# A change to a kernel

A Trainium2 kernel in raw Bass for eight cores. Each change is traced through the code before it is run; then its result is given, and at the end why.

## The inputs

From the reference program:

~~~python
kernel_name = 'mk_seq_postln_d1_jaxref_1024_b1b399'
~~~

The reference program's inputs, by name, type and shape, before any split over the cores:

~~~text
L0_attn_x: float32 [4, 4096, 1024]
L0_attn_ln1_g: float32 [1024]
L0_attn_ln1_b: float32 [1024]
L0_attn_wq: float32 [1024, 1024]
L0_attn_wk: float32 [1024, 1024]
L0_attn_wv: float32 [1024, 1024]
L0_attn_wo: float32 [1024, 1024]
L0_attn_bo: float32 [1024]
L0_attn_ln2_g: float32 [1024]
L0_attn_ln2_b: float32 [1024]
L0_attn_w_ff1: float32 [1024, 4096]
L0_attn_b_ff1: float32 [4096]
L0_attn_w_ff2: float32 [4096, 1024]
L0_attn_b_ff2: float32 [1024]
L0_attn_w_d: float32 [1024, 1024]
L0_attn_b_d: float32 [1024]
L0_ffn_w_gate: int32 [3072, 1024]
L0_ffn_w_up: int32 [3072, 1024]
L0_ffn_w_down: int32 [1024, 3072]
~~~

## The kernel

This version passes the check below. Parts that the changes do not touch are left out, as marked.

~~~python
import numpy as np
import ml_dtypes
from contextlib import ExitStack
import concourse.bass as bass
import concourse.mybir as mybir
from concourse.bass_utils import run_bass_kernel_spmd
F32 = mybir.dt.float32
BF16 = mybir.dt.bfloat16
I32 = mybir.dt.int32
AF = mybir.ActivationFunctionType
ALU = mybir.AluOpType
AX = mybir.AxisListType
BF = ml_dtypes.bfloat16
D = 1024
# ... lines 15 to 18 left out
KB = 1024
# ... lines 20 to 32 left out
    def at(self, event):
        return self, self.value[event]
# ... lines 35 to 38 left out
    def wait_ge(self, sig, value):
        if self.passed.get(sig.name, 0) < value:
            self.passed[sig.name] = value
            self.e.wait_ge(sig.sem, value)
def build_nc():
# ... lines 44 to 47 left out
    wq_d = nc.dram_tensor("wq", [128, 8192], F32, kind="ExternalInput")
    wv_d = nc.dram_tensor("wv", [128, 8192], F32, kind="ExternalInput")
    wo_d = nc.dram_tensor("wo", [128, 8192], F32, kind="ExternalInput")
    f1_d = nc.dram_tensor("wff1", [4 * 128, 8192], F32, kind="ExternalInput")
    f2_d = nc.dram_tensor("wff2", [4 * 128, 8192], F32, kind="ExternalInput")
    wd_d = nc.dram_tensor("wdd", [128, 8192], F32, kind="ExternalInput")
    wg_d = nc.dram_tensor("wgT", [3 * 128, 8192], BF16, kind="ExternalInput")
    wu_d = nc.dram_tensor("wuT", [3 * 128, 8192], BF16, kind="ExternalInput")
    wn_d = nc.dram_tensor("wdT", [3 * 128, 8192], BF16, kind="ExternalInput")
    bias_d = nc.dram_tensor("bias", [3 * 128, D], F32, kind="ExternalInput")
# ... lines 58 to 61 left out
    def at(name, cols, dtype, off):
        return nc.alloc_sbuf_tensor_at(name, [128, cols], dtype, offset=base + off)
    oR, oT, oS3, oS4, oS0, oS1, oS2, oG, oXA, oBI, oM = [
# ... lines 65 to 74 left out
    S = {k: at("S%d" % k, 8192, BF16, o)
         for k, o in ((0, oS0), (1, oS1), (2, oS2), (3, oS3), (4, oS4))}
    HT = [at("HT%d" % k, 4096, BF16, oG + 8 * KB * k) for k in range(2)]
    CT = at("CT", 2048, BF16, oXA)
    xh2 = at("xh2", 8192, BF16, oS0)
    GB = [at("GB%d" % k, 4096, BF16, oG + 8 * KB * k) for k in range(2)]
    qn = at("qn", 2048, BF16, oXA)
    Sbc = at("Sbc", 1024, F32, oXA + 4 * KB)
# ... lines 83 to 91 stand in the diff
    qc = at("qc", 1024, F32, oS2 + 12 * KB)
    ED = at("ED", 1024, F32, oS0)
    CC = at("CC", 1024, F32, oS0 + 4 * KB)
    WX = at("WX", 6144, BF16, oXA)
    WG = [at("WG%d" % k, 4096, BF16, o) for k, o in enumerate((oS4, oS1))]
    WU = [at("WU%d" % k, 4096, BF16, o + 8 * KB) for k, o in enumerate((oS4, oS1))]
    WN = [at("WN%d" % k, 4096, BF16, o) for k, o in enumerate((oS0 + 8 * KB, oS3))]
# ... lines 99 to 107 left out
    P = [PS[:, k * 1024:(k + 1) * 1024] for k in range(4)]
    def bank(b, k=1):
        return PS[:, b * 512:(b + k) * 512]
    ident = pv[:, 66:130].bitcast(BF16)
    b1col = lambda c: b1b[:, c:c + 1]
    pcol = lambda o, c: pv[:, o + c:o + c + 1]
    G1, G2, B2, BF1, B1, CEPS = 0, 8, 16, 24, 56, 64
    lcol = lambda L, k: ln[:, 24 * (L % 8) + k:24 * (L % 8) + k + 1]
    MU, VAR, NM, RS, SH, TMP = 12, 13, 14, 15, 16, 17
# ... lines 117 to 133 left out
    wk4 = S[0][:, :].rearrange("p (q c n) -> p q c n", q=4, c=8)
    gs = lambda c, hf: T[:, c * 2048 + hf * 1024:c * 2048 + hf * 1024 + 512]
# ... lines 136 to 142 stand in the diff
    UNITS = [(k, k // 4, k % 4) for k in range(8)]
    PRODS = [(k, q, m) for k in range(8) for q in range(2) for m in range(2)]
    bM1, bM3, bM4, bM5, bM2, bM7, bM6 = 2, 3, 4, 5, 6, 6, 7
    def tok(p, j, l):
        o = p * 1024 + l * 512
        return T[:, :].rearrange("p (c n) -> p c n", c=8)[:, 4 * j:4 * j + 4, o:o + 512]
# ... lines 149 to 154 left out
        return (WG, WU)[m][k % 2][:, :].rearrange("p (c n) -> p c n", c=8)[
            :, 4 * j:4 * j + 4, o:o + 128]
# ... lines 157 to 162 stand in the diff
        i, l = hc // 2, t // 4
        return gview(k)[:, i, hc % 2, l ^ i, (t % 4) * 128:(t % 4) * 128 + 128]
    two = lambda a: a.rearrange("p (x n) -> p x n", x=2)
# ... lines 166 to 198 left out
    cwpair = {0: (0, 1), 1: (2, 0), 2: (1, 2), 3: (0, 1)}
    prot = [1, 3, 2, 0]
# ... lines 201 to 225 stand in the diff
        return Signal(nc, es, "d_" + name, events, 16)
    d_pv, d_ones, d_bo, d_bf2, d_bd = [dsig(k) for k in ("pv", "ones", "bo", "bf2", "bd")]
    d_xa = [dsig("xa%d" % k, (k, k + 8)) for k in range(8)]
# ... lines 229 to 237 stand in the diff
    d_xu = {k: dsig("xu%d" % k, (8 + k,)) for k in (2, 3)}
    d_xt = [dsig("xt%d" % k, range(12 + k, 32, 4)) for k in range(4)]
    d_qt = [dsig("qt%d" % k, range(16 + k, 28, 2)) for k in range(2)] + \
        [dsig("qt%d" % k, (26 + k,)) for k in range(2, 6)]
    d_row = [dsig("row%d" % i, ("xc", "h2", "x3")) for i in range(16)]
# ... lines 243 to 262 left out
    v_ct = sig("v_ct", range(8))
    v_cw = sig("v_cw", (1, 3, 5, 7))
# ... lines 265 to 271 stand in the diff
    p_s_order = v_r.events
# ... lines 273 to 281 stand in the diff
    LTALL = [72 + t for t in range(6)]
    a_ln, a_rs = sig("a_ln", list(range(48)) + list(range(64, 72)) + LTALL + [78]), \
# ... lines 284 to 291 left out
    a_sh = sig("a_sh", list(range(32, 48)) + list(range(64, 72)) + LTALL)
# ... lines 293 to 304 stand in the diff
    a_t = sig("a_t", ["nm", "sq", "lv", "rs", "sh", "y"])
# ... lines 306 to 313 stand in the diff
    p_kq, p_k = sig("p_kq", KQ), sig("p_k", range(4, 32))
# ... lines 315 to 318 left out
    p_bw = sig("p_bw", (0,))
# ... lines 320 to 331 stand in the diff
        if u == 0:
# ... lines 333 to 340 left out
    def tensor_program(e):
        pe = Engine(e)
        free = {}
        def take(*banks):
            for b in banks:
                if b in free:
                    pe.wait_ge(*free[b])
        trb = [0]
        def transpose_tile(j):
            for hb in range(2):
# ... lines 351 to 356 left out
                for k in range(4):
                    c = 4 * hb + k
                    mm = e.transpose(pb[:, k * 128:(k + 1) * 128],
# ... lines 360 to 435 left out
        def ctx(h):
# ... lines 437 to 440 left out
            for ec in range(2):
                for c in range(8):
                    pe.wait_ge(*v_gs.at((c, hf)))
                    w = c * 1024 + h * 256 + ec * 128
                    mm = e.matmul(bank(b)[:, ec * 256:ec * 256 + 256], S[0][:, w:w + 128],
# ... lines 446 to 448 left out
        def cw(h):
            for dc in range(2):
# ... lines 451 to 454 left out
                for ec in range(2):
                    k = 2 * h + ec
                    for hf in range(2):
                        mm = e.matmul(
# ... lines 459 to 464 left out
        def attn(i):
# ... lines 466 to 468 left out
            for m in range(8):
                pe.wait_ge(*cw_ready(m))
                for hf in range(2):
                    mm = e.matmul(
                        P[pr][:, hf * 512:(hf + 1) * 512],
                        QT[:, m * 2048 + i * 128:m * 2048 + i * 128 + 128],
                        S[1][:, m * 1024 + hf * 512:m * 1024 + hf * 512 + 512],
                        start=(m == 0), stop=(m == 7))
# ... lines 477 to 490 stand in the diff
            free[b] = a_ge.at((n, hc))
        def second(n, tile, ws, wt):
            pr = spair[n, tile]
            take(2 * pr, 2 * pr + 1)
            pe.wait_ge(*w_in(wt))
            for hc in range(8):
                pe.wait_ge(*(a_ge.at((n, hc)) if n < 16 else v_g.at((n - 16, hc))))
                for hf in range(2):
                    mm = e.matmul(
                        P[pr][:, hf * 512:(hf + 1) * 512],
                        GB[n % 2][:, hc * 512 + tile * 128:hc * 512 + tile * 128 + 128],
                        S[ws][:, hc * 1024 + hf * 512:hc * 1024 + hf * 512 + 512],
                        start=(hc == 0), stop=(hc == 7))
            mm.then_inc(*p_s((n, tile)))
            free[2 * pr] = free[2 * pr + 1] = v_r.at((n, tile))
        def wd_tile(i):
            pr = wpair[i]
            take(2 * pr, 2 * pr + 1)
            pe.wait_ge(*w_in("wd"))
            pe.wait_ge(*d_x2[i % 3].at(i))
            for c in range(8):
                for hf in range(2):
                    mm = e.matmul(
                        P[pr][:, hf * 512:(hf + 1) * 512], x2T_of(i)[:, c * 128:c * 128 + 128],
                        S[4][:, c * 1024 + hf * 512:c * 1024 + hf * 512 + 512],
                        start=(c == 0), stop=(c == 7))
            mm.then_inc(*p_w(i))
            free[2 * pr] = free[2 * pr + 1] = v_u.at(i)
        fk = [0]
        def gated(n, hc, sw, wt, done, freed):
            t = n % 4
            b = frot[fk[0] % 4]
            fk[0] += 1
            take(b)
            pe.wait_ge(*w_in(wt))
            for j in range(4 * t, 4 * t + 4):
                pe.wait_ge(*d_row[j].at("x3"))
            for c in range(8):
                mm = e.matmul(
                    bank(b), S[sw][:, c * 1024 + hc * 128:c * 1024 + hc * 128 + 128],
                    T[:, c * 2048 + t * 512:c * 2048 + t * 512 + 512],
                    start=(c == 0), stop=(c == 7))
            mm.then_inc(*done((n, hc)))
            free[b] = freed.at((n, hc))
        def prod(b, lhs, rhs, start=True, stop=True):
            for c in range(4):
                mm = e.matmul(bank(b), lhs[:, c, :], rhs[:, c, :],
                              start=start and c == 0, stop=stop and c == 3)
            return mm
# ... lines 540 to 552 stand in the diff
                free[0] = free[1] = v_r.at((n, tile))
        def down(f):
            if f[0] == "b":
                half_second(*f[1:])
# ... lines 557 to 561 left out
            for hc in range(4):
                for hf in range(2):
                    mm = e.matmul(bank(hf), gtile(k, hc, t),
                                  WN[k % 2][:, hc * 1024 + hf * 512:hc * 1024 + hf * 512 + 512],
# ... lines 566 to 571 stand in the diff
            behind3, behind6 = fillers(k, q, m)
            pe.wait_ge(*g_w.at(u))
            take(bM5)
            prod(bM5, wsum(m, q, 3), tok(p, 1, 1))
            take(bM2)
            prod(bM2, wsum(m, q, 2), tok(p, 0, 0)).then_inc(*p_m(u + ("Q",)))
            take(bM4)
            pe.wait_ge(*v_t.at((p, 21)))
# ... lines 580 to 650 left out
        for i in range(28, 32):
            q_tile(i)
            if i == 29:
# ... lines 654 to 656 left out
                for hf in range(2):
                    mm = e.matmul(P[2][:, hf * 512:(hf + 1) * 512], ones[:, :],
# ... lines 659 to 675 left out
        for i in range(16):
# ... lines 677 to 699 stand in the diff
                gated(n + 1, hc, 1, "wu0", p_up, v_g)
            for tile in range(4):
                second(16 + n, tile, 3, "wn0")
        for u in PRODS:
# ... lines 704 to 707 left out
    def vector_program(e):
        ve = Engine(e)
# ... lines 710 to 727 left out
        def newton(L):
            mu, v, h, y, z, sh = [lcol(L, k) for k in (MU, VAR, NM, RS, TMP, SH)]
            hi, yi = h.bitcast(I32), y.bitcast(I32)
            ve.wait_ge(*v_ag.at(L))
            e.tensor_scalar(h, v, EPS, 0.5, ALU.add, ALU.mult).then_inc(*v_nt((L, 0)))
            ve.wait_ge(*v_nt.at((L, 0)))
            e.tensor_scalar(yi, hi, 1, None, ALU.logical_shift_right).then_inc(*v_nt((L, 1)))
            ve.wait_ge(*v_nt.at((L, 1)))
            e.tensor_scalar(yi, yi, -1.0, RSQ, ALU.mult, ALU.add).then_inc(*v_nt((L, 2)))
            for k in range(3):
                ve.wait_ge(*v_nt.at((L, 2 + 2 * k)))
                e.tensor_scalar(z, y, h, y, ALU.mult, ALU.mult).then_inc(*v_nt((L, 3 + 2 * k)))
                ve.wait_ge(*v_nt.at((L, 3 + 2 * k)))
                e.tensor_scalar(y, z, -1.5, y, ALU.add, ALU.mult).then_inc(*v_nt((L, 4 + 2 * k)))
            ve.wait_ge(*v_nt.at((L, 8)))
            e.tensor_scalar(sh, mu, y, -1.0, ALU.mult, ALU.mult).then_inc(*v_nt((L, 9)))
# ... lines 744 to 847 left out
        def down(f):
# ... lines 849 to 855 left out
            if k in (0, 4):
                ve.wait_ge(*v_r.at((16 + i // 4, i % 4)))
            else:
                ve.wait_ge(*v_r.at(("u", k - 1, t)))
            if k == 7 and (t == 6 or t in ASTAT):
                if t < 6:
                    ve.wait_ge(*a_y.at(t))
                e.scalar_tensor_tensor(
                    rrow(i), bank(b, 2), S127 * S127, rrow(i), ALU.mult, ALU.add,
                    accum_out=l4[:, 24:25] if t == 6 else lcol(72 + t, 0)).then_inc(*v_r(f))
# ... lines 866 to 871 stand in the diff
            ve.wait_ge(*p_m.at(u + ("1",)))
            ve.wait_ge(*a_q.at(u))
            if m:
                ve.wait_ge(*a_m.at((k, q, 1)))
            elif (k, q) != (0, 0):
# ... lines 877 to 885 left out
            e.tensor_tensor(CC[:, :], bank(bM3, 2), qc[:, :], ALU.add).then_inc(*v_m(u + ("C",)))
            down(behind3)
            ve.wait_ge(*v_m.at(u + ("D",)))
            e.tensor_tensor(ED[:, :], ED[:, :], bank(bM1, 2), ALU.add).then_inc(*v_m(u + ("S",)))
            ve.wait_ge(*p_m.at(u + ("6",)))
            ve.wait_ge(*v_m.at(u + ("S",)))
            e.tensor_tensor(ED[:, :], ED[:, :], bank(bM7, 2), ALU.add).then_inc(*v_m(u + ("F",)))
            if u == (7, 1, 1):
                gv = gview(7)[:, :, 1, 0, :]
# ... lines 895 to 897 left out
        def token_sum(p, x):
            B = lambda j, l: tok(p, j, l)
# ... lines 900 to 905 left out
            e.tensor_tensor(out, in0, in1, op).then_inc(*v_t((p, x)))
        def second(n, tile):
            i = 4 * (n % 4) + tile
            src = P[spair[n, tile]][:, :]
# ... lines 910 to 919 stand in the diff
            ve.wait_ge(*g_xd.at(i))
            ve.wait_ge(*a_x2.at(i))
# ... lines 922 to 929 stand in the diff
            src = dst if n == 0 else slh(8 * n + hc)
# ... lines 931 to 937 stand in the diff
            r15 = rrow(15)
            for k in range(4):
                r = r15[:, k * 256:(k + 1) * 256]
                ve.wait_ge(*p_lt.at(k))
                ve.wait_ge(*v_r.at(("u", 6, 7)))
                e.scalar_tensor_tensor(r, bank(LASTB[k])[:, 0:256], S127 * S127, r,
                                       ALU.mult, ALU.add).then_inc(*v_lt(k))
# ... lines 945 to 1017 left out
        for j in range(4, 8):
            ve.wait_ge(*d_row[j].at("h2"))
# ... lines 1020 to 1039 stand in the diff
                if n == 1 and hc == 3:
                    ve.wait_ge(*p_up.at((1, 7)))
                    ve.wait_ge(*p_w.at(15))
                    ve.wait_ge(*d_row[14].at("x3"))
                    ve.wait_ge(*d_row[15].at("x3"))
# ... lines 1045 to 1071 left out
    def scalar_program(e):
        ac = Engine(e)
# ... lines 1074 to 1121 left out
        def q_exp(i):
# ... lines 1123 to 1129 left out
            for h in range(4):
                op = e.activation(
                    qrow(i)[:, h * 256:(h + 1) * 256],
                    P[qpair(i)][:, h * 256:(h + 1) * 256], AF.Exp,
                    bias=qs[:, o + 4 + h:o + 5 + h], scale=0.25,
# ... lines 1135 to 1143 left out
        def attn_ln(i):
# ... lines 1145 to 1151 left out
            e.activation(xh2[:, (i % 8) * 1024:(i % 8 + 1) * 1024], rrow(i), AF.Identity,
                         bias=lcol(L, SH), scale=lcol(L, RS)).then_inc(*a_xh(i))
        def scale_h2(k, c):
# ... lines 1155 to 1157 left out
            e.activation(r, r, AF.Identity, bias=pcol(B2, c),
                         scale=pcol(G2, c)).then_inc(*a_h2((k, c)))
        def gelu(n, hc):
            ac.wait_ge(*p_f1.at((n, hc)))
            if n >= 2:
                ac.wait_ge(*p_s.at((n - 2, 3)))
            else:
                for i in range(28, 32):
                    ac.wait_ge(*q_turn(i).at(i))
# ... lines 1167 to 1184 stand in the diff
            e.activation(rrow(i), rrow(i), AF.Identity, bias=lcol(L, SH),
                         scale=lcol(L, RS)).then_inc(*a_xr(i))
# ... lines 1187 to 1193 stand in the diff
                if 8 * n + hc >= 10:
                    k = 8 * n + hc - 2
                    ac.wait_ge(*v_g.at((k // 8, k % 8)))
            e.activation(dst, bank(b), AF.Silu, scale=S127).then_inc(*a_si((n, hc)))
        def quad(k, q, m):
            u = (k, q, m)
            ac.wait_ge(*p_m.at(u + ("Q",)))
            if u != (0, 0, 0):
                before = PRODS[PRODS.index(u) - 1]
# ... lines 1203 to 1208 left out
            gv = gview(k)[:, :, q]
# ... lines 1210 to 1306 left out
        for c in range(4):
# ... lines 1308 to 1333 stand in the diff
        for k, q, m in PRODS:
# ... lines 1335 to 1355 left out
    def gpsimd_program(e):
        gp = Engine(e)
# ... lines 1358 to 1369 left out
        def add_bo(i):
            gp.wait_ge(*d_row[i].at("xc"))
            gp.wait_ge(*d_bo.at(0))
            e.tensor_tensor(rrow(i), rrow(i), BI[:, :], ALU.add).then_inc(*g_bo(i))
        def add_bff2(i):
            gp.wait_ge(*d_bf2.at(0))
            gp.wait_ge(*a_xh.at(i))
            e.tensor_tensor(rrow(i), rrow(i), BI[:, :], ALU.add).then_inc(*g_b2(i))
        def add_bd(i):
            gp.wait_ge(*d_xd[i % 2].at(i))
            gp.wait_ge(*d_bd.at(0))
# ... lines 1381 to 1386 stand in the diff
            gp.wait_ge(*v_m.at((k, q, 1, "CF"[x])))
            e.tensor_tensor(gv, gv, two((CC, ED)[x][:, :]), ALU.mult).then_inc(*g_m((k, q, x)))
        def weight_sums(k, q, m):
            u = (k, q, m)
            A = lambda i, j: wblk(k, m, q, i, j)
            gp.wait_ge(*(d_ug, d_uu)[m][k % 2].at(k))
            if k:
                gp.wait_ge(*p_m.at((k - 1, q, m, "1")))
# ... lines 1395 to 1416 left out
        gp.wait_ge(*p_cw.at(7))
        gp.wait_ge(*d_row[15].at("xc"))
# ... lines 1419 to 1421 left out
        gp.wait_ge(*p_o.at(15))
        gp.wait_ge(*d_row[14].at("h2"))
        load(1, f2_d, 0, "f2_0")
# ... lines 1425 to 1454 stand in the diff
        for k in range(8):
# ... lines 1456 to 1468 left out
    def sync_program(e):
        sp = Engine(e)
# ... lines 1471 to 1478 left out
        def turn_q(i):
            i0 = i - 16
            dst = QT[:, :].rearrange("p (m n) -> p m n", m=8)[:, :, i0 * 128:(i0 + 1) * 128]
            sp.wait_ge(*v_qn.at(i))
            sp.wait_ge(*v_xn.at(15))
            e.dma_start_transpose(dst, qrow(i)).then_inc(*q_turn(i)(i))
        def load_xc(i):
            e.dma_start(rrow(i), x_d[(16 + i) * 128:(17 + i) * 128, :]).then_inc(*d_row[i]("xc"))
        def load_xd(i):
# ... lines 1488 to 1506 stand in the diff
            for src, dst, done in ((wg_d, WG, d_ug), (wu_d, WU, d_uu)):
                rows = src[r * 128:(r + 1) * 128, :].rearrange("p (c n) -> p c n", c=8)
                e.dma_start(dst[k % 2][:, :].rearrange("p (c n) -> p c n", c=8),
                            rows[:, :, h:h + 512]).then_inc(*done[k % 2](k))
        def load_down(k):
            r, h = 1 + (k % 4) // 2, 4096 * (k % 2)
            e.dma_start(WN[k % 2][:, :],
                        wn_d[r * 128:(r + 1) * 128, h:h + 4096]).then_inc(*d_un[k % 2](k))
# ... lines 1515 to 1557 left out
        for i in range(16):
            sp.wait_ge(*a_xh.at(i))
            sp.wait_ge(*p_cx.at(3))
            e.dma_start_transpose(Tcol(i), xh2[:, (i % 8) * 1024:(i % 8 + 1) * 1024]
                                  ).then_inc(*d_row[i]("h2"))
            if i == 12:
                sp.wait_ge(*g_bo.at(15))
# ... lines 1565 to 1579 stand in the diff
        load_gate_up(1)
        load_down(0)
        for k in range(7):
            sp.wait_ge(*p_s.at(("u", k - 1, 7) if k else (19, 3)))
            load_down(k + 1)
            if k < 6:
                sp.wait_ge(*p_m.at((k, 1, 1, "6")))
# ... lines 1587 to 1631 left out
    bias = np.concatenate([np.broadcast_to(f(k), (128, D)) for k in ("bo", "b_ff2", "b_d")], 0)
# ... lines 1633 to 1637 left out
        bias=np.ascontiguousarray(bias), pvec=pvec,
    )
    in_maps = []
    for core in range(8):
# ... lines 1642 to 1653 left out
    for core in range(8):
# ... lines 1655 to 1657 left out
~~~

## The check

Each version is built for the chip and then run in the instruction-level simulator with its race detector on. The run must end, and the outputs must be finite and agree with the reference within bounds. A version can fail by a data race, a semaphore race, a deadlock, NaN or inf, wrong values, a read of memory that it has not written, or a refusal by the build. The simulator fills memory that was never written with NaN and refuses most reads of bytes that still belong to an earlier tile. The race detector takes semaphore waits and drains, with what follows from them, as order. Queue order serves between TensorE's matmuls and transposes, except in the row-tile case below; on another engine it does not order a compute instruction's write after an earlier compute instruction's read, whatever the distance. It also counts as data races, when nothing orders them, two engines on one PSUM bank and 32-partition quadrant, reads included; two matmuls from different row tiles of one tiling mode into one bank and quadrant; and two Pool instructions in which different Q7 cores both read or both write the same 16 partitions, the cores being counted from each operand's start partition. A wait on an engine's compute instruction covers its earlier compute instructions. Most reads of SBUF or PSUM bytes last written under another tensor's name are refused, padding included.

## Change 1, to the kernel above

~~~diff
--- before.py
+++ after.py
@@ -83,9 +83,16 @@
     xsD = at("xsD", 2048, F32, oXA)
     acc = at("acc", 1024, F32, oBI)
     BI = at("BI", 1024, F32, oBI)
-    x2b = at("x2b", 3072, BF16, oS2)
-    x2T = at("x2T", 3072, BF16, oS2 + 6 * KB)
-    x3b = at("x3b", 2048, BF16, oS2 + 12 * KB)
+    x2b = at("x2b", 3072, BF16, oS2 + 8 * KB)
+    x2T = [at("x2T%d" % k, 1024, BF16, oS2 + o * KB) for k, o in enumerate((14, 0, 2))]
+    x3b = at("x3b", 2048, BF16, oS2 + 4 * KB)
+    F1 = [at("F1_%d" % k, 4096, BF16, oS0 + 8 * KB * k) for k in range(2)]
+    F2 = [at("F2_%d" % k, 4096, BF16, oS3 + 8 * KB * k) for k in range(2)]
+    FT = [at("FT%d" % k, 6144, BF16, o) for k, o in enumerate((oS4, oS1))]
+    FX = at("FX", 3072, BF16, oXA)
+    fq = at("fq", 1024, F32, oS1 + 12 * KB)
+    fE = at("fE", 1024, F32, oS2)
+    fC = at("fC", 1024, F32, oS2 + 4 * KB)
     junk = at("junk", 1024, BF16, oS2)
     TX = at("TX", 6144, BF16, oS2)
     TY = at("TY", 4096, BF16, oS3 + 8 * KB)
@@ -136,7 +143,7 @@
     rrow = lambda i: R[:, i * 1024:(i + 1) * 1024]
     xd = lambda i: xsD[:, (i % 2) * 1024:(i % 2 + 1) * 1024]
     x2b_of = lambda i: x2b[:, (i % 3) * 1024:(i % 3 + 1) * 1024]
-    x2T_of = lambda i: x2T[:, (i % 3) * 1024:(i % 3 + 1) * 1024]
+    x2T_of = lambda i: x2T[i % 3][:, :]
     x3b_of = lambda i: x3b[:, (i % 2) * 1024:(i % 2 + 1) * 1024]
     slh = lambda k: sl[:, (k % 2) * 512:(k % 2) * 512 + 512]
     Tcol = lambda i: T[:, :].rearrange("p (c n) -> p c n", c=8)[:, :, i * 128:(i + 1) * 128]
@@ -157,6 +164,26 @@
     def wsum(m, q, x):
         o = ((q * 2 + m) * 3 + x - 1) * 512
         return WX[:, o:o + 512].rearrange("p (c n) -> p c n", c=4)
+    FUNITS = range(12)
+    FSETS = [("f", k, q) for k in FUNITS for q in range(2)]
+    def ftsum(p, x):
+        return FT[p][:, (x - 1) * 2048:x * 2048].rearrange("p (c n) -> p c n", c=4)
+    def fblk(k, q, i, j):
+        o = i * 256 + q * 128
+        return F1[k % 2][:, :].rearrange("p (c n) -> p c n", c=8)[:, 4 * j:4 * j + 4, o:o + 128]
+    def fwsum(q, x):
+        o = (q * 3 + x - 1) * 512
+        return FX[:, o:o + 512].rearrange("p (c n) -> p c n", c=4)
+    def ffillers(k, q):
+        if k == 0:
+            return [("b", 3, 2 * q + n // 2, n % 2) for n in range(4)]
+        return [("f", k - 1, 4 * q + n) for n in range(4)]
+    def fadds(f, n):
+        if f[0] == "b":
+            return [f[1:3]] if f[3] == 1 else []
+        return [f + (0,), f + (1,)] if n == 1 else [f]
+    def fdone(k, t):
+        return ("f", k, t, 1) if k < 11 and t % 4 == 1 else ("f", k, t)
     def gview(k):
         return GB[k % 2][:, :].rearrange("p (i q l n) -> p i q l n", i=2, q=2, l=2)
     def gtile(k, hc, t):
@@ -201,25 +228,22 @@
     opair = lambda i: prot[(i + 1) % 4]
     spair, wpair = {}, {}
     pk = 16
-    for n in range(12):
+    for n in range(3):
         for t in range(4):
             pk += 1
             spair[n, t] = pk % 2
-    for s in range(18):
-        if s < 16:
-            pk += 1
-            spair[12 + s // 4, s % 4] = pk % 2
-        if s >= 2:
-            pk += 1
-            wpair[s - 2] = pk % 2
+    for t in range(4):
+        spair[3, t] = 0
+    fpair = [(2 * t) % 3 for t in range(8)]
+    for t in range(16):
+        wpair[t] = (2 * t + 1) % 3 if t < 8 else t % 2
+    pk = 15
     for n in range(4):
         for t in range(4):
             pk += 1
             spair[16 + n, t] = pk % 2 if n < 3 else 0
     arot, frot = [6, 7, 4, 5, 0, 1], [4, 5, 6, 7]
     fbank = lambda n, hc: arot[hc % 6] if n == 0 else frot[hc % 4]
-    s_f1 = [2, 3, 0, 1]
-    s_f2 = [1, 4, 2, 3]
     def sig(name, events):
         return Signal(nc, es, name, events)
     def dsig(name, events=(0,)):
@@ -229,9 +253,10 @@
     d_xb = [dsig("xb%d" % k, range(16 + k, 32, 2)) for k in range(2)]
     d_wk = [dsig("wk%d" % k) for k in range(4)]
     d_S = [dsig("S%d" % k, ev) for k, ev in enumerate((
-        ("wv", "f1_2", "wg0"), ("wq", "f2_0", "f1_3", "wu0"), ("wo", "f1_0", "f2_2"),
-        ("f1_1", "f2_3", "wn0"), ("f2_1", "wd")))]
+        ("wv", "wg0"), ("wq", "f2_0", "wu0"), ("wo", "f1_0"), ("wn0",), ("wd",)))]
     w_in = lambda name: [d for d in d_S if name in d.value][0].at(name)
+    d_f1 = [dsig("f1u%d" % b, range(b, 12, 2)) for b in range(2)]
+    d_f2 = [dsig("f2u%d" % b, range(b, 12, 2)) for b in range(2)]
     d_ug = [dsig("ug%d" % b, range(b, 8, 2)) for b in range(2)]
     d_uu = [dsig("uu%d" % b, range(b, 8, 2)) for b in range(2)]
     d_un = [dsig("un%d" % b, range(b, 8, 2)) for b in range(2)]
@@ -265,7 +290,10 @@
     v_o = sig("v_o", range(16))
     v_nm = sig("v_nm", list(range(32, 48)) + list(range(64, 72)) + LTAIL)
     v_h2 = sig("v_h2", range(4, 8))
-    v_r = sig("v_r", [(n, t) for n in range(19) for t in range(4)] +
+    v_r = sig("v_r", [(n, t) for n in range(3) for t in range(4)] +
+              [x for u in FSETS for n, f in enumerate(ffillers(*u[1:])) for x in fadds(f, n)] +
+              [("f", 11, t) for t in range(8)] +
+              [(n, t) for n in range(16, 19) for t in range(4)] +
               [f[1:3] if f[0] == "b" else f for u in PRODS for f in fillers(*u)
                if f[0] == "u" or f[3] == 1] +
               [("u", 7, t) for t in TAIL])
@@ -273,9 +301,11 @@
     v_u = sig("v_u", range(16))
     v_nt = sig("v_nt", [(L, k) for L in range(48, 64) for k in range(10)])
     v_g = sig("v_g", [(n, hc) for n in range(4) for hc in range(8)])
-    v_m = sig("v_m", [u + (x,) for u in PRODS for x in "DCSF"])
+    v_m = sig("v_m", [u + (x,) for u in FSETS for x in "ECDSF"] +
+              [u + (x,) for u in PRODS for x in "DCSF"])
     v_y = sig("v_y", (0,))
-    v_t = sig("v_t", [(0, x) for x in (1, 2, 3, 12, 21)] + [(1, x) for x in (1, 3, 21, 2, 12)])
+    v_t = sig("v_t", [("f", p, x) for p in range(2) for x in (1, 2, 3, 12, 21)] +
+              [(0, x) for x in (1, 2, 3, 12, 21)] + [(1, x) for x in (1, 3, 21, 2, 12)])
     v_end = sig("v_end", [14, "y0", "y1"])
     v_lt = sig("v_lt", range(4))
     v_lb = sig("v_lb", range(4))
@@ -293,12 +323,13 @@
     a_xh = sig("a_xh", range(16))
     a_h2 = sig("a_h2", [(0, c) for c in range(8)] + [(1, c) for c in range(4)] +
                [(k, c) for k in (2, 3) for c in range(8)])
-    a_ge = sig("a_ge", [(n, hc) for n in range(16) for hc in range(8)])
+    a_ge = sig("a_ge", [(n, hc) for n in range(4) for hc in range(8)] +
+               [u + (x,) for u in FSETS for x in "CF"])
     a_x2 = sig("a_x2", range(16))
     a_x3 = sig("a_x3", range(16))
     a_xr = sig("a_xr", range(16))
     a_si = sig("a_si", [(n, hc) for n in range(4) for hc in range(8)])
-    a_q = sig("a_q", PRODS)
+    a_q = sig("a_q", FSETS + PRODS)
     a_m = sig("a_m", [(k, q, x) for k in range(8) for q in range(2) for x in range(2)])
     a_y = sig("a_y", range(8))
     a_sq = sig("a_sq", [(t, x) for t in ASTAT for x in range(2)])
@@ -306,8 +337,8 @@
     g_ac = sig("g_ac", range(32))
     g_bo, g_b2, g_xd = sig("g_bo", range(16)), sig("g_b2", range(16)), sig("g_xd", range(16))
     g_y = sig("g_y", range(8, 14))
-    g_ws = sig("g_ws", PRODS)
-    g_w = sig("g_w", PRODS)
+    g_ws = sig("g_ws", FSETS + PRODS)
+    g_w = sig("g_w", FSETS + PRODS)
     g_m = sig("g_m", [(k, q, x) for k in range(8) for q in range(2) for x in range(2)
                       if (k, q, x) != (7, 1, 1)])
     p_tt = sig("p_tt", [(j, hb) for j in range(10) for hb in range(2)])
@@ -320,12 +351,13 @@
     p_cx = sig("p_cx", range(4))
     p_cw = sig("p_cw", range(8))
     p_o = sig("p_o", range(16))
-    p_f1 = sig("p_f1", [(n, hc) for n in range(16) for hc in range(8)])
+    p_f1 = sig("p_f1", [(n, hc) for n in range(4) for hc in range(8)])
     p_s = sig("p_s", p_s_order)
     p_w = sig("p_w", range(16))
     p_gt = sig("p_gt", [(n, hc) for n in range(4) for hc in range(8)])
     p_up = sig("p_up", [(n, hc) for n in range(4) for hc in range(8)])
-    p_m = sig("p_m", [u + (x,) for u in PRODS for x in "Q136"])
+    p_m = sig("p_m", [u + (x,) for u in FSETS for x in "Q4316"] +
+              [u + (x,) for u in PRODS for x in "Q136"])
     p_lt = sig("p_lt", range(4))
     exps = lambda j: a_ex.at((j, 3) if j < 4 else j)
     def ht_done(u):
@@ -477,14 +509,14 @@
             mm.then_inc(*p_o(i))
             free[2 * pr] = free[2 * pr + 1] = v_o.at(i)
         def ff1(n, hc):
-            q, t = n // 4, n % 4
+            t = n
             b = fbank(n, hc)
             take(b)
-            pe.wait_ge(*w_in("f1_%d" % q))
+            pe.wait_ge(*w_in("f1_0"))
             for c in range(8):
                 pe.wait_ge(*(v_h2.at(c) if t == 1 and c >= 4 else a_h2.at((t, c))))
                 mm = e.matmul(
-                    bank(b), S[s_f1[q]][:, c * 1024 + hc * 128:c * 1024 + hc * 128 + 128],
+                    bank(b), S[2][:, c * 1024 + hc * 128:c * 1024 + hc * 128 + 128],
                     T[:, c * 2048 + t * 512:c * 2048 + t * 512 + 512],
                     start=(c == 0), stop=(c == 7))
             mm.then_inc(*p_f1((n, hc)))
@@ -540,13 +572,13 @@
         def half_second(n, tile, part):
             if part == 0:
                 take(0, 1)
-            pe.wait_ge(*w_in("wn0"))
+            pe.wait_ge(*w_in("wn0" if n >= 16 else "f2_0"))
             for hc in range(4 * part, 4 * part + 4):
-                pe.wait_ge(*v_g.at((n - 16, hc)))
+                pe.wait_ge(*(v_g.at((n - 16, hc)) if n >= 16 else a_ge.at((n, hc))))
                 for hf in range(2):
                     mm = e.matmul(bank(hf),
                                   GB[n % 2][:, hc * 512 + tile * 128:hc * 512 + tile * 128 + 128],
-                                  S[3][:, hc * 1024 + hf * 512:hc * 1024 + hf * 512 + 512],
+                                  S[3 if n >= 16 else 1][:, hc * 1024 + hf * 512:hc * 1024 + hf * 512 + 512],
                                   start=(hc == 0), stop=(hc == 7))
             if part == 1:
                 mm.then_inc(*p_s((n, tile)))
@@ -566,6 +598,64 @@
                                   start=(hc == 0), stop=(hc == 3))
             mm.then_inc(*p_s(f))
             free[0] = free[1] = v_r.at(f)
+        def ff2_half(k, t, hf, b):
+            for hc in range(4):
+                mm = e.matmul(bank(b), gtile(k, hc, t),
+                              F2[k % 2][:, hc * 1024 + hf * 512:hc * 1024 + hf * 512 + 512],
+                              start=(hc == 0), stop=(hc == 3))
+            return mm
+        def ff_down(f, n):
+            if f[0] == "b":
+                half_second(*f[1:])
+                return
+            k, t = f[1], f[2]
+            pe.wait_ge(*d_f2[k % 2].at(k))
+            pe.wait_ge(*a_ge.at(("f", k, 1, "F")))
+            done = fadds(f, n)
+            for hf in range(2):
+                take(hf)
+                mm = ff2_half(k, t, hf, hf)
+                if len(done) == 2:
+                    mm.then_inc(*p_s(done[hf]))
+            if len(done) == 1:
+                mm.then_inc(*p_s(f))
+            free[0], free[1] = v_r.at(done[0]), v_r.at(done[-1])
+        def ff_set(k, q):
+            p, u = k // 6, ("f", k, q)
+            A = lambda i, j: fblk(k, q, i, j)
+            fill = ffillers(k, q)
+            pe.wait_ge(*g_w.at(u))
+            take(bM5)
+            prod(bM5, fwsum(q, 3), tok(p, 1, 1))
+            take(bM2)
+            prod(bM2, fwsum(q, 2), tok(p, 0, 0)).then_inc(*p_m(u + ("Q",)))
+            ff_down(fill[0], 0)
+            take(bM4)
+            pe.wait_ge(*v_t.at(("f", p, 21)))
+            prod(bM4, A(1, 1), tok(p, 1, 0)).then_inc(*p_m(u + ("4",)))
+            take(bM3)
+            prod(bM3, A(0, 0), tok(p, 0, 1)).then_inc(*p_m(u + ("3",)))
+            ff_down(fill[1], 1)
+            take(bM1)
+            prod(bM1, fwsum(q, 1), ftsum(p, 1)).then_inc(*p_m(u + ("1",)))
+            ff_down(fill[2], 2)
+            take(bM6)
+            pe.wait_ge(*a_q.at(u))
+            prod(bM7, A(0, 1), ftsum(p, 3))
+            prod(bM6, A(1, 0), ftsum(p, 2)).then_inc(*p_m(u + ("6",)))
+            ff_down(fill[3], 3)
+            free[bM5] = a_q.at(u)
+            free[bM4] = v_m.at(u + ("C",))
+            free[bM1] = free[bM3] = v_m.at(u + ("S",))
+            free[bM7] = free[bM6] = v_m.at(u + ("F",))
+        def ff_last(t):
+            b = 2 * fpair[t]
+            take(b, b + 1)
+            pe.wait_ge(*d_f2[1].at(11))
+            pe.wait_ge(*a_ge.at(("f", 11, 1, "F")))
+            ff2_half(11, t, 0, b)
+            ff2_half(11, t, 1, b + 1).then_inc(*p_s(("f", 11, t)))
+            free[b] = free[b + 1] = v_r.at(("f", 11, t))
         def quad(k, q, m):
             p, u = k // 4, (k, q, m)
             A = lambda i, j: wblk(k, m, q, i, j)
@@ -677,23 +767,22 @@
             attn(i)
         for hc in range(8):
             ff1(0, hc)
-        for n in range(12):
+        for n in range(3):
             for hc in range(8):
                 ff1(n + 1, hc)
             for tile in range(4):
-                second(n, tile, s_f2[n // 4], "f2_%d" % (n // 4))
-        for s in range(20):
-            if s < 16:
-                second(12 + s // 4, s % 4, s_f2[3], "f2_3")
+                second(n, tile, 1, "f2_0")
+        for _, k, q in FSETS:
+            ff_set(k, q)
+        for s in range(16):
+            if s < 8:
+                ff_last(s)
+            wd_tile(s)
             for k in range(2):
-                if s < 12:
-                    ff1(13 + s // 4, 2 * (s % 4) + k)
-                elif s < 16:
-                    gated(0, 2 * (s - 12) + k, 0, "wg0", p_gt, a_si)
-                else:
-                    gated(0, 2 * (s - 16) + k, 1, "wu0", p_up, v_g)
-            if 2 <= s < 18:
-                wd_tile(s - 2)
+                if 8 <= s < 12:
+                    gated(0, 2 * (s - 8) + k, 0, "wg0", p_gt, a_si)
+                elif s >= 12:
+                    gated(0, 2 * (s - 12) + k, 1, "wu0", p_up, v_g)
         for n in range(3):
             for hc in range(8):
                 gated(n + 1, hc, 0, "wg0", p_gt, a_si)
@@ -866,6 +955,55 @@
             else:
                 e.scalar_tensor_tensor(rrow(i), bank(b, 2), S127 * S127, rrow(i), ALU.mult,
                                        ALU.add).then_inc(*v_r(f))
+        def ff_add(f):
+            k, t = f[1], f[2]
+            i = 8 * (k // 6) + t
+            b, cols = (2 * fpair[t] if k == 11 else 0), slice(0, 1024)
+            if len(f) == 4:
+                cols = slice(f[3] * 512, f[3] * 512 + 512)
+            ve.wait_ge(*p_s.at(f))
+            ve.wait_ge(*v_r.at((i // 4, i % 4) if k in (0, 6) else fdone(k - 1, t)))
+            e.tensor_tensor(rrow(i)[:, cols], rrow(i)[:, cols], bank(b, 2)[:, cols],
+                            ALU.add).then_inc(*v_r(f))
+        def ff_adds(f, n):
+            for x in fadds(f, n):
+                if f[0] == "b":
+                    second(*x)
+                else:
+                    ff_add(x)
+        def ff_set(k, q):
+            u = ("f", k, q)
+            fill = ffillers(k, q)
+            before = FSETS[FSETS.index(u) - 1] if u != FSETS[0] else None
+            ff_adds(fill[0], 0)
+            ve.wait_ge(*p_m.at(u + ("4",)))
+            ve.wait_ge(*a_q.at(u))
+            if before:
+                ve.wait_ge(*a_ge.at(before + ("F",)))
+            e.tensor_tensor(fE[:, 0:512], bank(bM4), fq[:, 0:512],
+                            ALU.subtract).then_inc(*v_m(u + ("E",)))
+            ve.wait_ge(*p_m.at(u + ("3",)))
+            e.tensor_tensor(fC[:, :], bank(bM3, 2), fq[:, :], ALU.add).then_inc(*v_m(u + ("C",)))
+            ff_adds(fill[1], 1)
+            ve.wait_ge(*p_m.at(u + ("1",)))
+            e.tensor_tensor(fE[:, 512:1024], bank(bM1), fq[:, 512:1024],
+                            ALU.subtract).then_inc(*v_m(u + ("D",)))
+            ve.wait_ge(*v_m.at(u + ("D",)))
+            e.tensor_tensor(fE[:, :], fE[:, :], bank(bM1, 2), ALU.add).then_inc(*v_m(u + ("S",)))
+            ff_adds(fill[2], 2)
+            ve.wait_ge(*p_m.at(u + ("6",)))
+            ve.wait_ge(*v_m.at(u + ("S",)))
+            e.tensor_tensor(fE[:, :], fE[:, :], bank(bM7, 2), ALU.add).then_inc(*v_m(u + ("F",)))
+            ff_adds(fill[3], 3)
+        def ff_token_sum(p, x):
+            B = lambda j, l: tok(p, j, l)
+            out, in0, in1, op = {
+                1: (ftsum(p, 1), B(0, 0), B(1, 1), ALU.add),
+                2: (ftsum(p, 2), B(0, 0), B(0, 1), ALU.add),
+                3: (ftsum(p, 3), B(1, 0), B(1, 1), ALU.add),
+                12: (B(0, 1), B(0, 1), B(1, 1), ALU.subtract),
+                21: (B(1, 0), B(1, 0), B(0, 0), ALU.subtract)}[x]
+            e.tensor_tensor(out, in0, in1, op).then_inc(*v_t(("f", p, x)))
         def quad(k, q, m):
             u = (k, q, m)
             behind3, behind6 = fillers(k, q, m)
@@ -910,10 +1048,8 @@
             ve.wait_ge(*p_s.at((n, tile)))
             if n < 4:
                 ve.wait_ge(*g_b2.at(i))
-            elif 16 <= n < 20:
+            else:
                 ve.wait_ge(*a_xr.at(i))
-            else:
-                ve.wait_ge(*v_r.at((n - 4, tile)))
             e.tensor_tensor(rrow(i), rrow(i), src, ALU.add).then_inc(*v_r((n, tile)))
         def w_out(i):
             ve.wait_ge(*p_w.at(i))
@@ -922,8 +1058,7 @@
             e.tensor_tensor(rrow(i), P[wpair[i]][:, :], xd(i), ALU.add).then_inc(*v_u(i))
             ve.wait_ge(*v_u.at(i))
             ln_stats(48 + i, rrow(i))
-            if i < 14:
-                newton(48 + i)
+            newton(48 + i)
         fk = [8]
         def gate_up(n, hc, b):
             dst = GB[n % 2][:, hc * 512:(hc + 1) * 512]
@@ -931,7 +1066,7 @@
             ve.wait_ge(*a_si.at((n, hc)))
             ve.wait_ge(*p_up.at((n, hc)))
             if n > 0:
-                ve.wait_ge(*p_s.at((16 + n - 2, 3)))
+                ve.wait_ge(*p_s.at((16 + n - 2, 3) if n > 1 else ("f", 11, 7)))
             e.scalar_tensor_tensor(dst, src, S127 * S127, bank(b),
                                    ALU.mult, ALU.mult).then_inc(*v_g((n, hc)))
         def last_tile():
@@ -1020,20 +1155,28 @@
         for c in range(4, 8):
             r = T[:, c * 2048 + 512:c * 2048 + 1024]
             e.tensor_scalar(r, r, pcol(G2, c), pcol(B2, c), ALU.mult, ALU.add).then_inc(*v_h2(c))
-        for n in range(12):
+        for n in range(3):
             for tile in range(4):
                 second(n, tile)
-        for s in range(20):
-            if s < 16:
-                second(12 + s // 4, s % 4)
-            else:
+            if n == 0:
+                ve.wait_ge(*p_f1.at((1, 7)))
+                for x in (1, 2, 3, 12, 21):
+                    ff_token_sum(0, x)
+        for _, k, q in FSETS:
+            ff_set(k, q)
+            n = 2 * (k - 1) + q
+            if 0 <= n < 5:
+                ve.wait_ge(*p_s.at((3, 3)))
+                ve.wait_ge(*p_f1.at((3, 7)))
+                ff_token_sum(1, (1, 2, 3, 12, 21)[n])
+        for s in range(16):
+            if s < 8:
+                ff_add(("f", 11, s))
+            w_out(s)
+            if s >= 12:
                 for k in range(2):
-                    gate_up(0, 2 * (s - 16) + k, frot[fk[0] % 4])
+                    gate_up(0, 2 * (s - 12) + k, frot[fk[0] % 4])
                     fk[0] += 1
-                if s in (17, 18):
-                    newton(48 + s - 3)
-            if 2 <= s < 18:
-                w_out(s - 2)
         for n in range(3):
             for hc in range(8):
                 gate_up(n + 1, hc, frot[(2 * hc + 1) % 4])
@@ -1167,18 +1310,34 @@
                 ac.wait_ge(*p_q.at(31))
             e.activation(GB[n % 2][:, hc * 512:(hc + 1) * 512], bank(fbank(n, hc)), AF.Gelu,
                          bias=pcol(BF1, (n // 4) * 8 + hc)).then_inc(*a_ge((n, hc)))
+        def ff_set(k, q):
+            u, at0 = ("f", k, q), FSETS.index(("f", k, q))
+            ac.wait_ge(*p_m.at(u + ("Q",)))
+            if at0:
+                ac.wait_ge(*v_m.at(FSETS[at0 - 1] + ("D",)))
+            else:
+                ac.wait_ge(*p_s.at((3, 3) if k else (2, 3)))
+            e.activation(fq[:, :], bank(bM5, 2), AF.Identity).then_inc(*a_q(u))
+            gv = gview(k)[:, :, q]
+            ac.wait_ge(*p_s.at(fdone(k - 2, 7) if k >= 2 else (2 + k, 3)))
+            for x, src, l in (("C", fC, 1), ("F", fE, 0)):
+                ac.wait_ge(*v_m.at(u + (x,)))
+                for i in range(2):
+                    op = e.activation(gv[:, i, l, :], two(src[:, :])[:, i, :], AF.Gelu,
+                                      bias=pcol(BF1, 4 * (k % 6 + 2) + 2 * i + q))
+                op.then_inc(*a_ge(u + (x,)))
         def x2_copy(i):
-            ac.wait_ge(*v_r.at((12 + i // 4, i % 4)))
+            ac.wait_ge(*v_r.at(fdone(5 if i < 8 else 11, i % 8)))
             if i >= 3:
                 ac.wait_ge(*d_x2[i % 3].at(i - 3))
-            else:
-                ac.wait_ge(*p_s.at((11, 3)))
             e.activation(x2b_of(i), rrow(i), AF.Identity).then_inc(*a_x2(i))
         def x3_act(i):
             L = 48 + i
             ac.wait_ge(*v_nt.at((L, 9)))
             if i >= 2:
                 ac.wait_ge(*d_row[i - 2].at("x3"))
+            else:
+                ac.wait_ge(*a_ge.at(("f", 11, 1, "C")))
             e.activation(x3b_of(i), rrow(i), AF.Identity, bias=lcol(L, SH),
                          scale=lcol(L, RS)).then_inc(*a_x3(i))
             ac.wait_ge(*a_x3.at(i))
@@ -1187,7 +1346,7 @@
         def silu(n, hc, b):
             ac.wait_ge(*p_gt.at((n, hc)))
             if n == 0:
-                ac.wait_ge(*p_s.at((14, 3)))
+                ac.wait_ge(*p_s.at(fdone(10, 7)))
                 dst = GB[0][:, hc * 512:(hc + 1) * 512]
             else:
                 dst = slh(8 * n + hc)
@@ -1308,26 +1467,26 @@
             scale_h2(1, c)
         for hc in range(8):
             gelu(0, hc)
-        for n in range(12):
+        for n in range(3):
             for hc in range(8):
                 gelu(n + 1, hc)
                 if n < 2:
                     scale_h2(n + 2, hc)
+        for _, k, q in FSETS:
+            ff_set(k, q)
+            if k == 10 or (k, q) == (11, 0):
+                x2_copy(2 * (k - 10) + q)
         fk = [0]
-        for s in range(20):
-            if 3 <= s < 17:
-                x3_act(s - 3)
-            if s < 16:
-                x2_copy(s)
-            if s < 12:
+        for s in range(16):
+            if s + 3 < 16:
+                x2_copy(s + 3)
+            if s >= 1:
+                x3_act(s - 1)
+            if 8 <= s < 12:
                 for k in range(2):
-                    gelu(13 + s // 4, 2 * (s % 4) + k)
-            elif s < 16:
-                for k in range(2):
-                    silu(0, 2 * (s - 12) + k, frot[fk[0] % 4])
+                    silu(0, 2 * (s - 8) + k, frot[fk[0] % 4])
                     fk[0] += 1
-            if s in (17, 18):
-                x3_act(s - 3)
+        x3_act(15)
         for n in range(3):
             for hc in range(8):
                 silu(n + 1, hc, frot[(2 * hc) % 4])
@@ -1381,6 +1540,27 @@
             e.tensor_tensor(xd(i), xd(i), BI[:, :], ALU.add).then_inc(*g_xd(i))
         def load(slot, src, row, name):
             e.dma_start(S[slot][:, :], src[row * 128:(row + 1) * 128, :]).then_inc(*d_S[slot](name))
+        def load_ff1(k):
+            r, h = (k % 6 + 2) // 2, 512 * (k % 2)
+            rows = f1_d[r * 128:(r + 1) * 128, :].rearrange("p (c n) -> p c n", c=8)
+            e.dma_start(F1[k % 2][:, :].rearrange("p (c n) -> p c n", c=8),
+                        rows[:, :, h:h + 512]).then_inc(*d_f1[k % 2](k))
+        def load_ff2(k):
+            r, h = (k % 6 + 2) // 2, 4096 * (k % 2)
+            e.dma_start(F2[k % 2][:, :],
+                        f2_d[r * 128:(r + 1) * 128, h:h + 4096]).then_inc(*d_f2[k % 2](k))
+        def ff_weight_sums(k, q):
+            u = ("f", k, q)
+            A = lambda i, j: fblk(k, q, i, j)
+            gp.wait_ge(*d_f1[k % 2].at(k))
+            if k:
+                gp.wait_ge(*p_m.at(("f", k - 1, q, "1")))
+            e.tensor_tensor(fwsum(q, 3), A(0, 0), A(0, 1), ALU.add)
+            e.tensor_tensor(fwsum(q, 2), A(1, 0), A(1, 1), ALU.add)
+            e.tensor_tensor(fwsum(q, 1), A(0, 0), A(1, 1), ALU.add).then_inc(*g_ws(u))
+            gp.wait_ge(*g_ws.at(u))
+            e.tensor_tensor(A(0, 1), A(0, 1), A(1, 1), ALU.subtract)
+            e.tensor_tensor(A(1, 0), A(1, 0), A(0, 0), ALU.subtract).then_inc(*g_w(u))
         def hidden(k, q, x):
             gv = gview(k)[:, :, q, 1 - x, :]
             gp.wait_ge(*a_m.at((k, q, x)))
@@ -1425,30 +1605,31 @@
         for i in range(16):
             add_bff2(i)
         gp.wait_ge(*d_row[15].at("h2"))
-        gp.wait_ge(*w_in("f2_0"))
-        load(3, f1_d, 1, "f1_1")
-        load(4, f2_d, 1, "f2_1")
-        for i in range(8, 16):
-            gp.wait_ge(*d_row[i].at("h2"))
-        load(0, f1_d, 2, "f1_2")
-        gp.wait_ge(*p_f1.at((3, 7)))
-        load(2, f2_d, 2, "f2_2")
-        gp.wait_ge(*p_s.at((3, 3)))
-        load(1, f1_d, 3, "f1_3")
-        gp.wait_ge(*p_f1.at((7, 7)))
-        load(3, f2_d, 3, "f2_3")
-        gp.wait_ge(*p_s.at((7, 3)))
-        load(4, wd_d, 0, "wd")
-        gp.wait_ge(*p_f1.at((11, 7)))
+        for k in range(2):
+            load_ff1(k)
+            load_ff2(k)
+        for q in range(2):
+            ff_weight_sums(0, q)
+        for k in range(12):
+            if k < 11:
+                for q in range(2):
+                    ff_weight_sums(k + 1, q)
+            gp.wait_ge(*p_m.at(("f", k, 1, "6")))
+            if k < 10:
+                load_ff1(k + 2)
+            if 1 <= k < 11:
+                gp.wait_ge(*p_s.at(fdone(k - 1, 7)))
+                load_ff2(k + 1)
+            if k == 5:
+                load(4, wd_d, 0, "wd")
         load(0, wg_d, 0, "wg0")
-        for i in range(12):
+        gp.wait_ge(*v_m.at(("f", 11, 1, "D")))
+        load(1, wu_d, 0, "wu0")
+        for i in range(16):
             add_bd(i)
-        gp.wait_ge(*p_f1.at((15, 7)))
-        load(1, wu_d, 0, "wu0")
-        for i in range(12, 16):
-            add_bd(i)
-        gp.wait_ge(*p_s.at((15, 3)))
-        load(3, wn_d, 0, "wn0")
+            if i == 9:
+                gp.wait_ge(*p_s.at(("f", 11, 7)))
+                load(3, wn_d, 0, "wn0")
         gp.wait_ge(*v_u.at(15))
         for u in PRODS[:4]:
             weight_sums(*u)
@@ -1488,19 +1669,19 @@
             if i >= 2:
                 sp.wait_ge(*v_u.at(i - 2))
             else:
-                sp.wait_ge(*p_cw.at(7))
+                sp.wait_ge(*p_m.at(("f", 11, 1, "1")))
             e.dma_start(xd(i), x_d[(16 + i) * 128:(17 + i) * 128, :]).then_inc(*d_xd[i % 2](i))
         def turn_x2(i):
             sp.wait_ge(*a_x2.at(i))
             if i >= 3:
                 sp.wait_ge(*p_w.at(i - 3))
-            else:
-                sp.wait_ge(*p_s.at((11, 3)))
+            elif i:
+                sp.wait_ge(*a_ge.at(("f", 11, 1, "F")))
             e.dma_start_transpose(x2T_of(i).rearrange("p (c n) -> p c n", c=8),
                                   x2b_of(i)).then_inc(*d_x2[i % 3](i))
         def turn_x3(i):
             sp.wait_ge(*a_x3.at(i))
-            sp.wait_ge(*p_f1.at((12 + i // 4, 7)))
+            sp.wait_ge(*p_m.at(("f", 5 if i < 8 else 11, 1, "6")))
             e.dma_start_transpose(Tcol(i), x3b_of(i)).then_inc(*d_row[i]("x3"))
         def load_gate_up(k):
             r, h = 1 + (k % 4) // 2, 512 * (k % 2)
@@ -1565,15 +1746,17 @@
                 e.dma_start(BI[:, :], bias_d[128:256, :]).then_inc(*d_bf2(0))
         sp.wait_ge(*g_b2.at(15))
         e.dma_start(BI[:, :], bias_d[256:384, :]).then_inc(*d_bd(0))
+        turn_x2(0)
         load_xd(0)
         load_xd(1)
-        for s in range(20):
-            if 1 <= s < 17:
-                turn_x2(s - 1)
-            if s >= 4:
-                turn_x3(s - 4)
-            if 2 <= s < 16:
-                load_xd(s)
+        turn_x2(1)
+        turn_x2(2)
+        for s in range(16):
+            if s + 3 < 16:
+                turn_x2(s + 3)
+            if s + 2 < 16:
+                load_xd(s + 2)
+            turn_x3(s)
         sp.wait_ge(*p_w.at(15))
         load_gate_up(0)
         sp.wait_ge(*p_up.at((3, 7)))
~~~

### Trace

1. Hunks in order.
- Buffers: `x2b`, `x2T`, `x3b` move inside oS2. New names are `F1` (oS0, 2x8 KiB), `F2` (oS3), `FT` (oS4 and oS1, 12 KiB each), `FX` (oXA), `fq` (oS1+12 KiB, 4 KiB), `fE` (oS2), `fC` (oS2+4 KiB).
- Helpers `FSETS`, `ffillers`, `fadds`, `fdone`; then the pair tables `spair`, `fpair`, `wpair`.
- Signals: `d_S` and `p_f1` shrink, `d_f1`/`d_f2` are new, and `v_r`, `v_m`, `v_t`, `a_ge`, `a_q`, `g_ws`, `g_w`, `p_m` get ("f",k,q) events.
- Tensor: `ff1` covers four chunks, `half_second` also serves n=3 from S[1], and `ff_down`, `ff_set`, `ff_last` are new, with a new main order.
- Vector: `ff_add`, `ff_set`, token sums, new order. Scalar: `ff_set`, moved waits in `x2_copy`, `x3_act`, `silu`.
- Pool: `load_ff1`, `load_ff2`, `ff_weight_sums`; the old load sequence goes. Sync: the order of `turn_x2`, `load_xd`, `turn_x3` and their waits change.

2. oS2 placement. `fE` is 0-4 KiB, `fC` 4-8, `x2b` 8-14, `x2T0` 14-16, `x2T1` 0-2, `x2T2` 2-4, `x3b` 4-8. Can `x2T1` land on a live `fE`? `turn_x2(1)` waits `a_ge.at(("f", 11, 1, "F"))`, the last Gelu that reads `fE`, and `turn_x2(2)` is issued behind that wait. `x3_act(0)` waits the "C" Gelu, the last reader of `fC`. These close.

3. PSUM in `ff_set`. M1 to M7 use bank 2 (M1), 6 (M2, then M7), 3 (M3), 4 (M4), 5 (M5) and 7 (M6). Scalar reads banks 5-6 into `fq`. Bank 6 is rewritten by M7 only after `pe.wait_ge(*a_q.at(u))`. Vector reads bank 4 for "E", 3-4 for "C", 2 for "D", 2-3 for "S", 6-7 for "F". `free[bM4]` waits "C", `free[bM1]` and `free[bM3]` wait "S", and `free[bM7]`, `free[bM6]` wait "F". Bank 5 is free at `a_q`, its only reader. No bank conflict inside a set.

4. Removed block in the Pool program. The old code, before writing S[0], had
`for i in range(8, 16): gp.wait_ge(*d_row[i].at("h2"))` then `load(0, f1_d, 2, "f1_2")`.
The new code has `gp.wait_ge(*d_row[15].at("h2"))` and then `load_ff1(k)` for k=0,1. `F1[0]` is oS0 bytes 0-8 KiB and `F1[1]` is 8-16 KiB. `xh2` is also at oS0, 16 KiB in eight slots of 2 KiB, slot i%8. So `load_ff1(0)` writes slots 0-3 (rows 8-11) and `load_ff1(1)` writes slots 4-7 (rows 12-15; each load fills its full 8 KiB).

5. Question: does the wait on row 15 order the transposes of rows 8-13 that read those slots? They are issued by `e.dma_start_transpose(Tcol(i), xh2[...]).then_inc(*d_row[i]("h2"))`, each with its own semaphore `d_row[i]`. The Trainium skill's DMA page says completion is not FIFO per issuing engine and that nothing orders DMAs across the sixteen engines; only the full count shows that a DMA is done. Row 15's count therefore says nothing about rows 8-13. Row 14 is covered by the printed `gp.wait_ge(*d_row[14].at("h2"))`.

6. Is there another printed route to Pool? `add_bff2(i)` waits `d_bf2` and `a_xh(i)`. `a_xh` is Scalar's write of the slot, which comes before the transpose. `d_bf2` comes from a DMA issued by sync at i == 12, behind `g_bo`. Neither waits for a transpose's end. Scalar would need an earlier row's end to reuse a slot (row i-8), which reaches rows 0-7 at most. The few left-out Pool lines before `load(1, f2_d, 0, "f2_0")` cannot be read, but the removed loop was the printed wait for these rows. The DMA write of `F1` is thus unordered against the transposes' reads of `xh2` rows 8-13, on the printed lines.

7. `fq` next. It is bytes 12-16 KiB of oS1, and `S[1]` is 16 KiB at oS1. So `fq` covers columns 6144-8191 of S[1], which are hc 6 and 7 of "f2_0", loaded by `load(1, f2_d, 0, "f2_0")`. In the first set, (0,0), at0 = 0, so Scalar runs
`ac.wait_ge(*p_s.at((3, 3) if k else (2, 3)))` with k = 0, that is p_s (2,3). Then it writes all of `fq`.

8. Who still reads S[1]? `ffillers(0, 0)` gives ("b",3,0,0), ("b",3,0,1), ("b",3,1,0), ("b",3,1,1); `ffillers(0, 1)` gives tiles 2 and 3. `half_second(3, 0, 1)` takes hc 4-7 and reads `S[3 if n >= 16 else 1][:, hc * 1024 + ...]`, columns 4096-8191. That includes the columns `fq` has taken.

9. Question: does anything order this read against the `fq` write? Scalar starts after p_m "Q". TensorE then issues `half_second(3, 0, 0)`, takes bank 4, waits `v_t`, issues M4 and M3, and comes to `half_second(3, 0, 1)`. In that stretch no wait names `a_q(0,0)`; that one comes only before M7. Vector's "E" waits `a_q`, but TensorE does not wait "E" there. So the Scalar write and the TensorE read of the same bytes are unordered: a second race. The value is wrong as well, since the second-layer weights for chunk 3 are lost: fill[3], ("b",3,1,1), follows the `a_q` wait and certainly reads `fq` bytes as S[1]. Waiting for (3,3) there would have waited on tile 3, issued in set (0,1), so the wait on (2,3) is what lets the set move at all.

10. Other oS1 user: `FT[1]`, 0-12 KiB. `ff_token_sum(1, ...)` runs after set (1,0) or later and waits `p_s.at((3, 3))`. It closes. `load(1, wu_d, 0, "wu0")` waits "6" of the last set and "D", the last read of `fq`. It closes.

11. Remaining Pool and sync lines. `ff_weight_sums(k+1, q)` rewrites `FX` after `p_m` "1" of (k,q), ahead of which the TensorE reads of wsum 3 and 2 were issued. `load_ff1(k+2)` waits "6" of (k,1). `load_ff2(k+1)` waits `fdone(k - 1, 7)`. `load_xd(0)` writes oXA after "1" of (11,1), the last `FX` read. "wd" goes into oS4 after set (5,1), `FT[0]`'s last reader. All close.

12. Deadlock: set (0,0) needs `g_w`, which needs `d_f1` and Pool only, and `v_t` for p=0, emitted by Vector after its n=0 seconds. Scalar's `gv` wait for k=1 is p_s (3,3), which set (0,1) issues ahead of set (1,0). No cycle is seen.

13. Weighing. The transposes' reads against `load_ff1` come first and are unordered on every schedule for rows 8-13. The `fq` write against the TensorE read of S[1] follows and is likewise unordered; the same bytes would also be refused as another tensor's data or give wrong values, but that is met later. The forecast is a data race.

Verdict before the run: it fails with a data race (chance of passing: 4 in 100).

### Result

The version failed with a data race.

~~~text
RaceCondition: Single-core race (core 0)
READ(S1_53) without proper synchronization with prior op WRITE(fq_80) which is Activation instruction #367, but this READ is only synchronized with Activation instructions through #365.
Prior Instruction I-11051 : ACT Activation out=[dt.float32@fq_80_set:[[1024, 128], [1, 1024]]] in=[dt.float32@PS_set+2560:[[4096, 128], [1, 1024]], 0, 1, 0] func=ActivationFunctionType.Identity  update:S[a_q]++1
Current Instruction I-3122 :  PE Matmult out=[dt.float32@PS_set:[[4096, 128], [1, 512]]] in=[dt.bfloat16@S1_53_set+6144:[[8192, 128], [1, 512]], dt.bfloat16@GB1_62_set+3072:[[4096, 128], [1, 128]]] start_tensor_calc=False stop_tensor_calc=False tile_size=(128, 128) tile_position=(0, 0) 
~~~

## Trying a fix

Steps 7 to 9 found this: Activation #367 writes `fq`, and the matmul reads `S[1]` at element offset 6144, hc 6, synchronized only through #365. This repair gives `fq` bytes outside `S[1]`; oXA+8 to 12 KiB lies beyond `FX` and `xsD`, within `WX`.

~~~diff
--- before.py
+++ after.py
@@ -91,5 +91,5 @@
     FT = [at("FT%d" % k, 6144, BF16, o) for k, o in enumerate((oS4, oS1))]
     FX = at("FX", 3072, BF16, oXA)
-    fq = at("fq", 1024, F32, oS1 + 12 * KB)
+    fq = at("fq", 1024, F32, oXA + 8 * KB)
     fE = at("fE", 1024, F32, oS2)
     fC = at("fC", 1024, F32, oS2 + 4 * KB)
~~~

`fq` leaves the `f2_0` weights intact through tile (3,3). `FX` ends at 6 KiB and `xsD` at 8 KiB, and Pool writes `WX` only after `v_u` 15, behind Vector's last `fq` read. `WX` shows that the region reaches 12 KiB. The risks are an unprinted tensor at those bytes and a later fault in the new order; printed signal orders and the product signs agree on recount. Chance of passing: 77 in 100.

The patched version failed with a data race.

~~~text
RaceCondition: Single-core race (core 0)
WRITE(fq_80) without proper synchronization with prior op WRITE(BI_67) that updates d_bd to 16, but this WRITE only waited on d_bd >= 0. The prior op is SDMA packets on HWDGE queue of SP (qSPDynamicHW) engines 0,1,2,3,4,5,6,7,8,9,10,11,12,13,14,15 (#105 on engine 0).
Prior Instruction I-301 :  SP DMACopy out=[dt.float32@BI_67_set:[[1024, 128], [1, 1024]]] in=[dt.float32@bias_set+262144:[[1024, 128], [1, 1024]]] queue=qSPDynamicHW mode=Copy oob_is_err=True cce_op=AluOpType.bypass single_packet=False ant_dge_precooked=True  update:S[d_bd]+=16
Current Instruction I-11051 : ACT Activation out=[dt.float32@fq_80_set:[[1024, 128], [1, 1024]]] in=[dt.float32@PS_set+2560:[[4096, 128], [1, 1024]], 0, 1, 0] func=ActivationFunctionType.Identity  update:S[a_q]++1
~~~

### A second try, on top of the first

The first fault's cause stands, but the patch fell short: it moved `fq` onto another live tensor. Activation I-11051 now writes `fq_80` over bytes written as `BI_67` by SP's I-301, which copies the `b_d` rows and adds 16 to `d_bd`; Scalar waited for `d_bd` at 0 only. So oXA+8 to 12 KiB meets `BI`, which `WX` may reuse late but `add_bd` reads after the sets. Scalar waiting for `d_bd` would not help, for the bias would be lost. A repair with one place for `fq` needs 4 KiB dead from set (0,0) through (11,1): `FT[0]` covers only oS4 bytes 0 to 12 KiB, leaving 12 to 16. The one printed writer there meanwhile is the `wd` load after set (5,1), so it must follow the final `v_m` "D", which ends the `fq` reads.

~~~diff
--- before.py
+++ after.py
@@ -91,5 +91,5 @@
     FT = [at("FT%d" % k, 6144, BF16, o) for k, o in enumerate((oS4, oS1))]
     FX = at("FX", 3072, BF16, oXA)
-    fq = at("fq", 1024, F32, oXA + 8 * KB)
+    fq = at("fq", 1024, F32, oS4 + 12 * KB)
     fE = at("fE", 1024, F32, oS2)
     fC = at("fC", 1024, F32, oS2 + 4 * KB)
@@ -1621,8 +1621,7 @@
                 gp.wait_ge(*p_s.at(fdone(k - 1, 7)))
                 load_ff2(k + 1)
-            if k == 5:
-                load(4, wd_d, 0, "wd")
         load(0, wg_d, 0, "wg0")
         gp.wait_ge(*v_m.at(("f", 11, 1, "D")))
+        load(4, wd_d, 0, "wd")
         load(1, wu_d, 0, "wu0")
         for i in range(16):
~~~

The original loaded all of `S[4]` behind row 15's `h2` and `f2_0`; the first `fq` write has both behind it, through `g_w` and `p_s` (2,3), so earlier users of the bytes are done. `S[1]` and `BI` stay whole. `wd_tile(0)` waits for the later `wd`, and Pool's path to that load needs no `p_w`, so no cycle appears. What remains is a fault beyond the first set, which no run has reached. Chance of passing: 79 in 100.

The patched version passed the check.

Some lines that place tensors are left out, so that oS4+12 to 16 KiB is free for `fq` through the last set rests on the pass as well as on the printed lines. The patch cures the fault; it was not run on a chip. It gives up issuing the `wd` load after set (5,1). The first try could not place `BI`, whose offset is left out; its run shows that `BI` overlaps oXA+8 to 12 KiB. That the longer wait for `wd` is needed was not tested alone.

## Why change 1 failed

A write on one engine and a read of the same bytes on another need a wait, or a chain of waits, between them; the rule comes from the check and the code. Before the change, the `f2_0` weights in S[1] were overwritten by `load(1, f1_d, 3, "f1_3")`, behind `gp.wait_ge(*p_s.at((3, 3)))`. Values on a chip would be wrong too: the Trainium skill says that engines synchronise only through semaphores, and the filler ("b",3,1,1), behind the `a_q` wait, reads overwritten weights whatever the timing.

The second fault came from the first patch. Bytes behind an offset belong to each live tensor that covers them, and a late user such as `WX` shows that they exist, not that they are idle. A wait orders such a reuse but does not bring back the data.

The trace in hindsight. Steps 7 to 9 decided it: bytes, chunk and reader match the message. Step 13 ranked another pair first, "come first and are unordered on every schedule for rows 8-13". The patched version keeps the wait on row 15 before `load_ff1` and passes, so that conclusion, and those of steps 5 and 6, do not hold for this check.

Within one queue of one DMA engine a later packet's write comes after an earlier packet's read. The transposes of rows 8-15 go out on sync's queue with the same shape, so row 15's full count also shows that the earlier reads of `xh2` are over, if the packets spread over the same engines. Step 5's "Row 15's count therefore says nothing about rows 8-13" is not true of those reads, and `load_ff1` overwrites only what they read.

Step 9's remark on waiting for (3,3) agrees with the patched version, which leaves that wait alone. Step 12's absence of deadlock is supported by the pass.

To carry over. When a change moves the last readers of a buffer into a later phase, check every new tensor placed over that buffer against those moved reads, the first set's wait included.
